# A change to a kernel

A Trainium2 kernel in raw Bass. Each change is traced through the code before it is run; then its result is given, and at the end why.

## The inputs

From the reference program:

~~~python
kernel_name = 'mk_adaln_d1_jaxref_r4_0fc955'
~~~

The reference program's inputs, by name, type and shape:

~~~text
L0_attn_x: float32 [2, 2048, 256]
L0_attn_ln_w: float32 [256]
L0_attn_ln_b: float32 [256]
L0_attn_f_W_in: float32 [1024, 256]
L0_attn_f_W_conv: float32 [512, 4]
L0_attn_f_b_conv: float32 [512]
L0_attn_f_W_x: float32 [48, 512]
L0_attn_f_W_dt: float32 [512, 16]
L0_attn_f_b_dt: float32 [512]
L0_attn_f_A_log: float32 [512, 16]
L0_attn_f_D: float32 [512]
L0_attn_f_W_out: float32 [256, 512]
L0_attn_b_W_in: float32 [1024, 256]
L0_attn_b_W_conv: float32 [512, 4]
L0_attn_b_b_conv: float32 [512]
L0_attn_b_W_x: float32 [48, 512]
L0_attn_b_W_dt: float32 [512, 16]
L0_attn_b_b_dt: float32 [512]
L0_attn_b_A_log: float32 [512, 16]
L0_attn_b_D: float32 [512]
L0_attn_b_W_out: float32 [256, 512]
L0_ffn_gate_w: float32 [8, 256]
L0_ffn_w1: float32 [8, 256, 256]
L0_ffn_b1: float32 [8, 256]
L0_ffn_w2: float32 [8, 256, 256]
L0_ffn_b2: float32 [8, 256]
L0_ffn_w3: float32 [8, 256, 256]
L0_ffn_b3: float32 [8, 256]
L0_ffn_sw1: float32 [512, 256]
L0_ffn_sw2: float32 [512, 256]
L0_ffn_sw3: float32 [256, 512]
L0_c: float32 [2, 256]
L0_wmod: float32 [256, 1536]
~~~

## The kernel

This version passes the check below. Parts that the changes do not touch are left out, as marked.

~~~python
from contextlib import ExitStack
import concourse.bass as bass
from concourse import mybir
ALU = mybir.AluOpType
ACT = mybir.ActivationFunctionType
AX_X = mybir.AxisListType.X
F32 = mybir.dt.float32
BF16 = mybir.dt.bfloat16
P = 128
BATCH, SEQ, DM = 2, 2048, 256
DI = 2 * DM
DS = 16
DR = DM // 16
TAPS = 4
HALO = TAPS - 1
TB = 512
NBLK = BATCH * SEQ // TB
SEG = SEQ // TB
NT = TB // P
KD = DM // P
NC = DI // P
GN = 4
NG = DS // GN
UNITS = NC * NG
STEPS = 2 * NBLK
NE = 8
BIG = 3.4e38
EPS = 1e-5
ROWS = 2 * DS
G_USES = (
    [("weight", e) for e in range(4)] + [("T", 0), ("weight", 4), ("weight", 5), ("gate", 0), ("weight", 6), ("weight", 7)],
    [("mask", e) for e in range(4)] + [("T", 1)] + [("mask", e) for e in (4, 5, 6, 7)] + [("wmT", 1)])
G_FIRST = ([("T", 0), ("gate", 0)], [("T", 1), ("wmT", 1)])
H_USES = 2 * NE + NC
Y_USES = 2 * NE
ROUTE = 10
STEP_USES = (
    [("out", 0, 0), ("out", 1, 1), ("xp", 0, 0), ("xp", 1, 1), ("xp", 2, 0), ("xp", 3, 1)]
    + [("z", c, c % 2) for c in range(NC)]
    + [("xdbl", 0, 0), ("dt", 0, 1), ("dt", 1, 0), ("dt", 2, 1), ("dt", 3, 0)])
XP_AT = [(5, 0), (5, 2), (7, 1), (8, 0)]
DT_AT = [(12, 0), (12, 2), (13, 0), (13, 2)]
FIRST_USES = [u for u in STEP_USES if u[0] in ("xp", "xdbl", "dt")]
def uses_of_step(step):
    if step == -1:
        return FIRST_USES
    if step == STEPS:
        return [u for u in STEP_USES if u[0] == "out"]
    own = [u for u in STEP_USES if u[0] in ("out", "z")]
    uses = own if step == STEPS - 1 else STEP_USES
    return [u for u in uses if u[0] != "out"] if step == 0 else uses
def bank_use(step, kind, index):
    bank = [u[2] for u in STEP_USES if u[:2] == (kind, index)][0]
    of_bank = lambda uses: [u[:2] for u in uses if u[2] == bank]
    if isinstance(step, int):
        return bank, (sum(len(of_bank(uses_of_step(k))) for k in range(-1, step))
                      + of_bank(uses_of_step(step)).index((kind, index)))
    mine = of_bank(STEP_USES)
    return bank, len(of_bank(FIRST_USES)) - 1 + len(mine) * step + mine.index((kind, index))
def mixer_and_experts(nc, A, out):
    with ExitStack() as top:
        sem = lambda name: top.enter_context(nc.semaphore(name))
        dram = lambda name, shape: nc.dram_tensor(name, shape, F32, kind="Internal").ap()
# ... lines 64 to 67 left out
        psum = top.enter_context(nc.psum_tensor("psum", [P, 8, TB], F32))
        keep = lambda name, shape, dt=F32: top.enter_context(nc.sbuf_tensor(name, shape, dt))
# ... lines 70 to 73 left out
        sb2 = lambda name, shape, dt=F32: mix.enter_context(nc.sbuf_tensor(name, shape, dt))
# ... lines 75 to 80 left out
        b_conv = sb2("b_conv", [P, 2, NC])
        b_dt = sb2("b_dt", [P, 2, NC])
        d_skip = sb2("d_skip", [P, 2, NC])
        limits = sb2("limits", [P, NBLK, 2])
        pre = ExitStack()
        sb1 = lambda name, shape, dt=F32: pre.enter_context(nc.sbuf_tensor(name, shape, dt))
# ... lines 87 to 94 left out
        X = sb1("X", [P, NBLK * NT, DM])
        H = sb1("H", [P, NBLK * NT, DM])
        stats = sb1("stats", [P, NBLK * NT, 6])
        mv = sb1("mv", [P, 2, NBLK * NT, 2])
        var_eps = sb1("var_eps", [P, 2, NBLK * NT])
        rstd = sb1("rstd", [P, 2, NBLK * NT])
        minus_half = sb1("minus_half", [P, SEG * NT])
        xnT_out = sb1("xnT_out", [P, 2, KD, TB])
        pre.close()
        xnT = sb2("xnT", [P, 2, KD, TB])
        xc = sb2("xc", [P, 2, NC, TB])
        dt = sb2("dt", [P, 2, NC, TB])
        sp_tmp = sb2("sp_tmp", [P, 2, TB])
        t_blk = sp_tmp[:, :, :].rearrange("p a b -> p (a b)")
        xp = sb2("xp", [P, 2, TB + HALO])
        halo = sb2("halo", [P, 2, NC, HALO])
        limit_now = sb2("limit_now", [P, 2, 2])
        sz = sb2("sz", [P, NC, TB])
        b_wide = sb2("b_wide", [P, 2, DS, TB])
        dbu = sb2("dbu", [P, 2, GN, TB])
        hst = sb2("hst", [P, 4, GN, TB])
        state = sb2("state", [P, 2, UNITS * GN])
        x_dbl = sb2("x_dbl", [48, TB])
        mix.close()
        PS_A, PS_U, PS_Y, PS_P = 0, 4, 5, 6
        ffn = ExitStack()
        sb3 = lambda name, shape, dt_=F32: ffn.enter_context(nc.sbuf_tensor(name, shape, dt_))
# ... lines 122 to 190 left out
        bank_free = [sem("bank_free0"), sem("bank_free1")]
        xp_head = sem("xp_head")
        xp_body = sem("xp_body")
        halo_saved = sem("halo_saved")
        conv_step = sem("conv_step")
        conv_done = sem("conv_done")
        xc_done = sem("xc_done")
        bc_stored = sem("bc_stored")
        rows_loaded = [[sem(f"rows_loaded{k}{g}") for g in range(NG)] for k in range(2)]
        sp_step = sem("sp_step")
        sp_done = sem("sp_done")
        dt_done = sem("dt_done")
        dtu_done = sem("dtu_done")
        exp_done = sem("exp_done")
        mult_done = sem("mult_done")
        scan_done = sem("scan_done")
        limit_set = sem("limit_set")
        prod_done = sem("prod_done")
        state_saved = sem("state_saved")
# ... lines 210 to 252 left out
        def meet(eng, n):
            eng.drain().then_inc(phase, 1)
            eng.wait_ge(phase, 5 * n)
        def time_order(ap, backward):
            return ap[:, ::-1] if backward else ap
        def wait_apart(eng):
            eng.sem_inc(waited, 1)
        def filled(eng, S, kind, index):
            bank, before = bank_use(S, kind, index)
            eng.wait_ge(bank_full[bank], before + 1)
            return PS_P + bank
        def drained(eng, S, kind, index):
            bank, before = bank_use(S, kind, index)
            eng.wait_ge(bank_free[bank], before + 1)
        def rows_ready(eng, is_c, g, q):
            eng.wait_ge(rows_loaded[is_c][g], 16 * (q + 1))
        def take_bank(pe, S, kind, index):
            bank, before = bank_use(S, kind, index)
            if not (isinstance(before, int) and before == 0):
                pe.wait_ge(bank_free[bank], before)
            return bank
        def run_steps(eng, step):
            step(0, 0, 0)
            step(0, 1, 1)
            with eng.Fori(1, NBLK - 1) as i:
                step(i, 0, 2 * i)
                step(i, 1, 2 * i + 1)
            step(NBLK - 1, 0, STEPS - 2)
            step(NBLK - 1, 1, STEPS - 1)
        def is_first(q):
            return isinstance(q, int) and q == 0
        def is_last(q):
            return isinstance(q, int) and q == STEPS - 1
        def run_blocks(eng, body):
            body(0, 0)
            body(1, 1)
            with eng.Fori(1, NBLK // 2 - 1) as k:
                for half in range(2):
                    body(half, 2 * k + half)
            body(0, NBLK - 2)
            body(1, NBLK - 1)
        def g_count(i, kind, index, bank):
            if isinstance(i, int) and i == -1:
                return G_FIRST[bank].index((kind, index))
            uses = G_USES[bank]
            if isinstance(i, int) and i == NBLK - 1:
                uses = [u for u in uses if u not in G_FIRST[bank]]
            return len(G_FIRST[bank]) + len(G_USES[bank]) * i + uses.index((kind, index))
        def g_bank(kind, index):
            return {"T": index, "gate": 0, "weight": 0, "mask": 1, "wmT": 1}[kind]
        def g_filled(eng, i, kind, index):
            bank = g_bank(kind, index)
            eng.wait_ge(g_full[bank], g_count(i, kind, index, bank) + 1)
        def g_drained(eng, i, kind, index):
            bank = g_bank(kind, index)
            eng.wait_ge(g_free[bank], g_count(i, kind, index, bank) + 1)
        def g_take(pe, i, kind, index):
            bank = g_bank(kind, index)
            before = g_count(i, kind, index, bank)
            if not (isinstance(before, int) and before == 0):
                pe.wait_ge(g_free[bank], before)
        @block.sync
        def _(sp):
# ... lines 316 to 344 left out
            def block_of(i, D):
                if D == 0:
                    return i
                return (i // SEG) * SEG + (SEG - 1 - i % SEG)
            def load_xnT(i, D):
                wait_apart(sp)
                sp.dma_start(xnT[:, D].rearrange("p k t -> p (k t)"),
                             xnT_dram[bass.ds(block_of(i, D), 1)].rearrange("k p n -> (k p) n")
                             ).then_inc(xnT_loaded[D], 16)
            def store_rows(q, D):
                drained(sp, q - 1, "xdbl", 0)
                sp.dma_start(bc_dram[D].rearrange("a (r t) -> (a r) t", r=ROWS), x_dbl[0:ROWS, :]
                             ).then_inc(bc_stored, 16)
            def spread_rows(is_c, g, q, D):
                if g == 0 and not is_c:
                    sp.wait_ge(bc_stored, 16 * (q + 1))
                    wait_apart(sp)
                if not is_first(q):
                    sp.wait_ge(prod_done if is_c else mult_done, UNITS * (q - 1) + UNITS - NG + g + 1)
                at = (DS * is_c + GN * g) * TB
                sp.dma_start(b_wide[:, is_c, g * GN:(g + 1) * GN, :].rearrange("p n t -> p (n t)"),
                             bc_dram[D, :, at:at + GN * TB].broadcast_to((P, GN * TB))
                             ).then_inc(rows_loaded[is_c][g], 16)
            def spread_first_rows(q, D):
                store_rows(q, D)
                for is_c, g in ((0, 0), (0, 1), (0, 2), (1, 0), (0, 3), (1, 1)):
                    spread_rows(is_c, g, q, D)
            def load_sum(i, D, q):
                if not is_first(q):
                    sp.wait_ge(t_stored, 16 * q)
                    wait_apart(sp)
                sp.wait_ge(dt_done, NC * (q + (1 if is_last(q) else 2)))
                wait_apart(sp)
                sp.dma_start(t_blk, t_dram[bass.ds(block_of(i, D), 1)].rearrange("k p n -> (k p) n")
                             ).then_inc(t_loaded, 16)
            def store_sum(i, D, q):
                drained(sp, q + 1, "out", 1)
                wait_apart(sp)
                sp.dma_start(t_dram[bass.ds(block_of(i, D), 1)].rearrange("k p n -> (k p) n"), t_blk
                             ).then_inc(t_stored, 16)
            load_xnT(0, 0)
            load_xnT(0, 1)
            spread_first_rows(0, 0)
            def step(i, D, q):
                before = (i if D else i - 1, 1 - D, q - 1)
                if not is_first(q):
                    load_sum(*before)
                for g in (2, 3):
                    spread_rows(1, g, q, D)
                if not is_first(q):
                    store_sum(*before)
                if not (isinstance(q, int) and q + 2 >= STEPS):
                    filled(sp, q, "z", 3)
                    load_xnT(i + 1, D)
                if not is_last(q):
                    spread_first_rows(q + 1, 1 - D)
            run_steps(sp, step)
            load_sum(NBLK - 1, 1, STEPS - 1)
            store_sum(NBLK - 1, 1, STEPS - 1)
            sp.wait_ge(t_stored, 16 * STEPS)
            meet(sp, 2)
            for dst, name in ((gate, "gate"), (fmod, None)):
                sp.dma_start(dst[:], mod_dram if name is None else A[name]).then_inc(f_gate_loaded, 16)
            def load_block(i):
                wait_apart(sp)
                sp.dma_start(xin[:].rearrange("p t d -> p (t d)"),
                             A["x"][bass.ds(i, 1)].rearrange("k p n -> (k p) n")).then_inc(f_in, 16)
                sp.dma_start(tin[:].rearrange("p t d -> p (t d)"),
                             t_dram[bass.ds(i, 1)].rearrange("k p n -> (k p) n")).then_inc(f_in, 16)
# ... lines 414 to 417 left out
            def store_block(i, half):
                sp.wait_ge(f_o, i + 1)
                wait_apart(sp)
                sp.dma_start(out[bass.ds(i, 1)].rearrange("k p n -> (k p) n"),
                             o_blk[:, half].rearrange("p t d -> p (t d)")).then_inc(f_out[half], 16)
# ... lines 423 to 434 left out
        def _(pool):
            nc.gpsimd.memset(ident[:], 0.0).then_inc(consts, 1)
            nc.gpsimd.memset(row_pick32[:], 0.0).then_inc(consts, 1)
            nc.gpsimd.memset(minus_half[:], -0.5).then_inc(consts, 1)
            pool.wait_ge(consts, 3)
            nc.gpsimd.affine_select(out=ident[:], in_=ident[:], compare_op=ALU.not_equal, fill=1.0,
                                    base=0, pattern=[[-1, P]], channel_multiplier=1).then_inc(consts, 1)
            for part in range(3):
                nc.gpsimd.affine_select(out=row_pick32[:], in_=row_pick32[:], compare_op=ALU.not_equal,
                                        fill=1.0, base=-32 * part, pattern=[[-1, 32]],
                                        channel_multiplier=1).then_inc(consts, 1)
                pool.wait_ge(consts, 5 + part)
            nc.gpsimd.tensor_copy(row_pick[:], row_pick32[:]).then_inc(consts, 1)
            for k in range(NBLK):
                bound = 0.0 if k % SEG == SEG - 1 else BIG
                nc.gpsimd.memset(limits[:, k, 0:1], bound).then_inc(consts, 1)
                nc.gpsimd.memset(limits[:, k, 1:2], -bound).then_inc(consts, 1)
            pool.wait_ge(consts, 8 + 2 * NBLK)
            span = SEG * NT
            for ln in range(2):
                for b in range(BATCH):
                    n = ln * BATCH + b
                    pool.wait_ge(p1_var, n + 1)
                    nc.gpsimd.tensor_tensor(rstd[:, ln, b * span:(b + 1) * span],
                                            var_eps[:, ln, b * span:(b + 1) * span], minus_half[:],
                                            ALU.pow).then_inc(p1_rstd, 1)
                if ln == 0:
                    for b in range(BATCH):
                        with pool.Fori(0, SEG) as s:
                            pool.wait_ge(p1_scaled, s + (b * SEG + 1))
                            Hb = H[:, bass.ds(s * NT + b * span, NT), :]
                            nc.gpsimd.tensor_tensor(Hb, Hb, mod[:, b, 0:1, :].broadcast_to((P, NT, DM)),
                                                    ALU.add).then_inc(h_done, 1)
            meet(pool, 1)
            nc.gpsimd.memset(state[:], 0.0).then_inc(zeroed, 1)
            nc.gpsimd.memset(halo[:], 0.0).then_inc(zeroed, 1)
            def set_limit(i, D):
                nc.gpsimd.tensor_copy(limit_now[:, D:D + 1, :], limits[:, bass.ds(i, 1), :]).then_inc(limit_set, 1)
            def clamp(dst, src, D, signal):
                nc.gpsimd.tensor_scalar(dst, src, limit_now[:, D, 0:1], limit_now[:, D, 1:2],
                                        ALU.min, ALU.max).then_inc(signal, 1)
            def save_halo(c, D, q):
                pool.wait_ge(limit_set, q + 1)
                drained(pool, q - 1, "xp", c)
                wait_apart(pool)
                edge = slice(TB, TB + HALO) if D == 0 else slice(0, HALO)
                clamp(halo[:, D, c, :], xp[:, c % 2, edge], D, halo_saved)
            def add_dt(c, D, q):
                pool.wait_ge(sp_done, NC * q + c + 1)
                nc.gpsimd.tensor_tensor(dt[:, D, c, :], dt[:, D, c, :], sp_tmp[:, c % 2, :],
                                        ALU.add).then_inc(dt_done, 1)
            def unit(u, D, q):
                g = u % NG
                U = UNITS * q + u
                last = TB - 1 if D == 0 else 0
                h = hst[:, u % 4, :, :]
                pool.wait_ge(scan_done, GN * U + GN)
                wait_apart(pool)
                clamp(state[:, D, u * GN:(u + 1) * GN].rearrange("p (a b) -> p a b", b=1),
                      h[:, :, last:last + 1], D, state_saved)
                rows_ready(pool, 1, g, q)
                pool.wait_ge(state_saved, U + 1)
                nc.gpsimd.tensor_tensor(h, h, b_wide[:, 1, g * GN:(g + 1) * GN, :],
                                        ALU.mult).then_inc(prod_done, 1)
            set_limit(0, 0)
            pool.wait_ge(zeroed, 2)
            for c in range(NC):
                save_halo(c, 0, 0)
            for c in range(NC):
                add_dt(c, 0, 0)
            def step(i, D, q):
                for t in range(UNITS):
                    ahead = not is_last(q)
                    if ahead and t == 2:
                        set_limit(i + D, 1 - D)
                    if ahead and t in (6, 7, 8, 9):
                        save_halo(t - 6, 1 - D, q + 1)
                    if ahead and t in (13, 14):
                        add_dt(2 * (t - 13), 1 - D, q + 1)
                    if t > 0:
                        unit(t - 1, D, q)
                    elif not is_first(q):
                        unit(UNITS - 1, 1 - D, q - 1)
                    if ahead and t in (13, 14):
                        add_dt(2 * (t - 13) + 1, 1 - D, q + 1)
            run_steps(pool, step)
            unit(UNITS - 1, 1, STEPS - 1)
            meet(pool, 2)
            nc.gpsimd.memset(minus_half3[:], -0.5).then_inc(f_const, 1)
            nc.gpsimd.memset(lower[:], 1.0).then_inc(f_const, 1)
            pool.wait_ge(f_const, 2)
            nc.gpsimd.affine_select(out=lower[:], in_=lower[:], compare_op=ALU.is_gt, fill=0.0, base=0,
                                    pattern=[[1, NE], [-1, NE]], channel_multiplier=0).then_inc(f_const, 1)
            pool.wait_ge(f_gate_loaded, 32)
            def mod_row(n, j):
                return fmod[:, bass.ds(n // SEG, 1), j:j + 1, :].rearrange(
                    "p a b d -> p (a b) d").broadcast_to((P, NT, DM))
            def norm_power(n):
                pool.wait_ge(f_var, n + 1)
                nc.gpsimd.tensor_tensor(frstd[:], fvar[:], minus_half3[:], ALU.pow).then_inc(f_rstd, 1)
            def norm_shift(n):
                pool.wait_ge(f_scaled, n + 1)
                nc.gpsimd.tensor_tensor(h2[:], h2[:], mod_row(n, 1), ALU.add).then_inc(f_h2, 1)
            def add_expert(e, half, i):
                pool.wait_ge(f_prod, 2 * NE * i + 2 * e + 2)
                if e > 1:
                    pool.wait_ge(f_y, (NE - 1) * i + e - 1)
                nc.gpsimd.tensor_tensor(y[:, half], y[:, half], prod[:, e % 2], ALU.add).then_inc(f_y, 1)
            def add_residual(half, i):
                pool.wait_ge(f_o_mul, 2 * i + 2)
                nc.gpsimd.tensor_tensor(o_blk[:, half], o_blk[:, half], x1[:, half], ALU.add).then_inc(f_o, 1)
            def body(half, i):
                ahead = not (isinstance(i, int) and i == NBLK - 1)
                for e in range(1, NE):
                    if ahead and e == 1:
                        norm_power(i + 1)
                    add_expert(e, half, i)
                    if ahead and e == 2:
                        norm_shift(i + 1)
                add_residual(half, i)
# ... lines 555 to 558 left out
        def _(act):
# ... lines 560 to 569 left out
            act.wait_ge(w_loaded, 16 * 9)
            nc.scalar.activation(neg_a[:], neg_a[:], ACT.Exp).then_inc(neg_a_done, 1)
            def copy_xnT(k):
                for half in range(2):
                    for kd in range(KD):
                        act.wait_ge(xnT_full, k * 4 + 2 * half + kd + 1)
                        if not isinstance(k, int):
                            act.wait_ge(xnT_stored[half], 16 * k)
                        nc.scalar.activation(xnT_out[:, half, kd, :], psum[:, 2 * half + kd, :], ACT.Identity,
                                             scale=ln_w[:, kd:kd + 1], bias=ln_b[:, kd:kd + 1]
                                             ).then_inc(xnT_copied, 1)
# ... lines 581 to 584 left out
            def copy_xp(c, D, q):
# ... lines 586 to 588 left out
                if c == 0 and not (isinstance(q, int) and q < 2):
                    filled(act, q - 1, "out", 1)
                edge = slice(0, HALO) if D == 0 else slice(TB, TB + HALO)
                body_ = slice(HALO, HALO + TB) if D == 0 else slice(0, TB)
                nc.scalar.activation(xp[:, c % 2, edge], halo[:, D, c, :], ACT.Copy).then_inc(xp_head, 1)
                bank = filled(act, q - 1, "xp", c)
                nc.scalar.activation(xp[:, c % 2, body_], psum[:, bank, :], ACT.Copy).then_inc(xp_body, 1)
                nc.scalar.activation(xc[:, D, c, :], psum[:, bank, :], ACT.Copy,
                                     scale=w_conv[:, D, c, HALO:TAPS]).then_inc(bank_free[bank - PS_P], 1)
            def silu_z(c, q):
                if not is_first(q):
                    act.wait_ge(yg_done, NC * q)
                bank = filled(act, q, "z", c)
                nc.scalar.activation(sz[:, c, :], psum[:, bank, :], ACT.Silu).then_inc(bank_free[bank - PS_P], 1)
            def silu_xc(c, D, q):
                act.wait_ge(conv_done, NC * q + c + 1)
                nc.scalar.activation(xc[:, D, c, :], xc[:, D, c, :], ACT.Silu,
                                     bias=b_conv[:, D, c:c + 1]).then_inc(xc_done, 1)
            def copy_x_dbl(q):
                if not is_first(q):
                    act.wait_ge(bc_stored, 16 * q)
                bank = filled(act, q - 1, "xdbl", 0)
                nc.scalar.activation(x_dbl[:], psum[0:48, bank, :], ACT.Copy).then_inc(bank_free[bank - PS_P], 1)
            def softplus(c, D, q):
                if not (isinstance(q, int) and q == 0 and c < 2):
                    act.wait_ge(dt_done, NC * q + c - 1)
                if isinstance(q, int) and q < 2:
                    pass
                else:
                    act.wait_ge(t_stored, 16 * (q - 1))
                bank = filled(act, q - 1, "dt", c)
                tmp = sp_tmp[:, c % 2, :]
                nc.scalar.activation(dt[:, D, c, :], psum[:, bank, :], ACT.Relu,
                                     bias=b_dt[:, D, c:c + 1]).then_inc(sp_step, 1)
                nc.scalar.activation(tmp, psum[:, bank, :], ACT.Abs,
                                     bias=b_dt[:, D, c:c + 1]).then_inc(bank_free[bank - PS_P], 1)
                drained(act, q - 1, "dt", c)
                nc.scalar.activation(tmp, tmp, ACT.Exp, scale=-1.0).then_inc(sp_step, 1)
                act.wait_ge(sp_step, 2 * (NC * q + c) + 2)
                nc.scalar.activation(tmp, tmp, ACT.Ln, bias=1.0).then_inc(sp_done, 1)
            def decay(u, n, D, q):
                c, g = divmod(u, NG)
                K = GN * (UNITS * q + u) + n
                if g == 0 and n == 0:
                    act.wait_ge(dt_done, NC * q + c + 1)
                if not (isinstance(K, int) and K < GN):
                    act.wait_ge(scan_done, K - GN + 1)
                nc.scalar.activation(psum[:, PS_A + n, :], dt[:, D, c, :], ACT.Exp,
                                     scale=neg_a[:, D, c, g * GN + n:g * GN + n + 1]).then_inc(exp_done, 1)
            act.wait_ge(zeroed, 2)
            for c in range(NC):
                copy_xp(c, 0, 0)
            for c in range(NC):
                silu_xc(c, 0, 0)
            copy_x_dbl(0)
            for c in range(NC):
                softplus(c, 0, 0)
            def step(i, D, q):
                for t in range(UNITS):
                    for n in range(GN):
                        if (t, n) == (10, 1):
                            silu_z(0, q)
                            silu_z(1, q)
                            if not is_last(q):
                                for c in range(NC):
                                    silu_xc(c, 1 - D, q + 1)
                            silu_z(2, q)
                            silu_z(3, q)
                        decay(t, n, D, q)
                        if is_last(q):
                            continue
                        if (t, n) in XP_AT:
                            copy_xp(XP_AT.index((t, n)), 1 - D, q + 1)
                        if (t, n) == (11, 1):
                            copy_x_dbl(q + 1)
                        if (t, n) in DT_AT:
                            softplus(DT_AT.index((t, n)), 1 - D, q + 1)
            run_steps(act, step)
            meet(act, 2)
            def h2_transposed(n, half):
                for kd in range(KD):
                    g_filled(act, n - 1, "T", kd)
                    nc.scalar.activation(h2T[:, half, kd, :], psum[:, kd, :], ACT.Copy).then_inc(g_free[kd], 1)
            def exp_scores(n):
                g_drained(act, n - 1, "gate", 0)
                nc.scalar.activation(score[:], score[:], ACT.Exp).then_inc(f_exp, 1)
            def route_hi(n, half):
                g_filled(act, n - 1, "wmT", 1)
                nc.scalar.activation(wm3[0:16, half, :], psum[0:16, 1, :], ACT.Copy).then_inc(f_whi, 1)
            def route_mid(n, half):
                g_drained(act, n - 1, "wmT", 1)
                nc.scalar.activation(wm_mid[:], wm_r[:], ACT.Copy).then_inc(f_wmid, 1)
                nc.scalar.activation(wm3[32:48, half, :], wm_r[:], ACT.Copy).then_inc(f_wmid, 1)
            def mask_row(e, i):
                if not (isinstance(i, int) and i == 0 and e < 2):
                    act.wait_ge(f_m3, 2 * (NE * i + e - 2) + 2)
                g_filled(act, i, "mask", e)
                nc.scalar.activation(mask_wide[:, e % 2, :], psum[:, 1, :], ACT.Copy).then_inc(g_free[1], 1)
            def silu_h1(e, i):
                for hc in range(2):
                    act.wait_ge(f_h1_full, H_USES * i + 2 * e + hc + 1)
                    if not (isinstance(i, int) and i == 0 and e < 2):
                        act.wait_ge(f_x2_full, Y_USES * i + 2 * e - 2)
                    nc.scalar.activation(h1[:, e % 2, hc, :], psum[:, 2 + hc, :], ACT.Silu,
                                         bias=b1[:, e, hc:hc + 1]).then_inc(f_h1, 1)
            def silu_shared(c, i):
                act.wait_ge(f_h1_full, H_USES * i + 2 * NE + c + 1)
                if not (isinstance(i, int) and i == 0 and c < 2):
                    act.wait_ge(f_sh_u, NC * i + c - 1)
                nc.scalar.activation(g_silu[:, c % 2, :], psum[:, 2 + c % 2, :], ACT.Silu).then_inc(f_h1, 1)
# ... lines 699 to 723 left out
        def _(dve):
# ... lines 725 to 741 left out
            def normalise(dst, src, ln, tile):
                nc.vector.tensor_scalar(dst[:, bass.ds(tile, 1), :].rearrange("p a n -> p (a n)"),
                                        src[:, bass.ds(tile, 1), :].rearrange("p a n -> p (a n)"),
                                        mv[:, ln, bass.ds(tile, 1), 0:1].rearrange("p a n -> p (a n)"),
                                        rstd[:, ln, bass.ds(tile, 1)],
                                        ALU.subtract, ALU.mult).then_inc(p1_norm, 1)
# ... lines 748 to 786 left out
            def conv(c, D, q):
                S = q - 1
                drained(dve, S, "xp", c)
                src = xp[:, c % 2, :]
                dst = xc[:, D, c, :]
                for j in range(HALO):
                    at = j if D == 0 else HALO - j
                    if j > 0:
                        dve.wait_ge(conv_step, (HALO - 1) * (NC * q + c) + j)
                    nc.vector.scalar_tensor_tensor(dst, src[:, at:at + TB], w_conv[:, D, c, j:j + 1], dst,
                                                   ALU.mult, ALU.add
                                                   ).then_inc(conv_step if j < HALO - 1 else conv_done, 1)
            def add_skip(c, D, q):
                dve.wait_ge(unit_summed, UNITS * q + NG * (c + 1))
                nc.vector.scalar_tensor_tensor(xc[:, D, c, :], xc[:, D, c, :], d_skip[:, D, c:c + 1],
                                               psum[:, PS_Y, :], ALU.mult, ALU.add).then_inc(y_skip, 1)
            def gate_y(c, D, q):
                dve.wait_ge(y_skip, NC * q + c + 1)
                drained(dve, q, "z", c)
                nc.vector.tensor_tensor(xc[:, D, c, :], xc[:, D, c, :], sz[:, c, :], ALU.mult
                                        ).then_inc(yg_done, 1)
            def add_out(S):
                dve.wait_ge(t_loaded, 16 * S)
                for b in range(2):
                    bank = filled(dve, S, "out", b)
                    dst = t_blk[:, b * TB:(b + 1) * TB]
                    nc.vector.tensor_tensor(dst, dst, psum[:, bank, :], ALU.add
                                            ).then_inc(bank_free[bank - PS_P], 1)
            def multiply(u, D, q):
                c, g = divmod(u, NG)
                U = UNITS * q + u
                if g == 0:
                    dve.wait_ge(dt_done, NC * q + c + 1)
                    dve.wait_ge(xc_done, NC * q + c + 1)
                    if not (isinstance(U, int) and U == 0):
                        dve.wait_ge(mult_done, U)
                    nc.vector.tensor_tensor(psum[:, PS_U, :], dt[:, D, c, :], xc[:, D, c, :], ALU.mult
                                            ).then_inc(dtu_done, 1)
                    dve.wait_ge(dtu_done, NC * q + c + 1)
                rows_ready(dve, 0, g, q)
                if not (isinstance(U, int) and U < 2):
                    dve.wait_ge(scan_done, GN * (U - 1))
                nc.vector.tensor_tensor(dbu[:, u % 2, :, :],
                                        psum[:, PS_U:PS_U + 1, :].broadcast_to((P, GN, TB)),
                                        b_wide[:, 0, g * GN:(g + 1) * GN, :], ALU.mult).then_inc(mult_done, 1)
            def scans(u, D, q):
                U = UNITS * q + u
                dve.wait_ge(mult_done, U + 1)
                if not (isinstance(U, int) and U < 4):
                    dve.wait_ge(unit_summed, U - 3)
                for n in range(GN):
                    dve.wait_ge(exp_done, GN * U + n + 1)
                    nc.vector.tensor_tensor_scan(
                        time_order(hst[:, u % 4, n, :], D), time_order(psum[:, PS_A + n, :], D),
                        time_order(dbu[:, u % 2, n, :], D), state[:, D, u * GN + n:u * GN + n + 1],
                        ALU.mult, ALU.add).then_inc(scan_done, 1)
# ... lines 843 to 846 left out
            def step(i, D, q):
                for t in range(UNITS):
                    if t == 2 and not is_first(q):
                        add_skip(3, 1 - D, q - 1)
                        gate_y(3, 1 - D, q - 1)
                    if t == 4 and not is_first(q):
                        add_out(q)
                    if t in (6, 10, 14):
                        add_skip((t - 6) // 4, D, q)
                    if t in (11, 12, 15):
                        gate_y({11: 0, 12: 1, 15: 2}[t], D, q)
                    if t + 1 < UNITS:
                        multiply(t + 1, D, q)
                    elif not is_last(q):
                        multiply(0, 1 - D, q + 1)
                    scans(t, D, q)
                    if is_last(q):
                        continue
                    if 5 <= t < 9:
                        conv(t - 5, 1 - D, q + 1)
            run_steps(dve, step)
            add_skip(3, 1, STEPS - 1)
            gate_y(3, 1, STEPS - 1)
            add_out(STEPS)
            meet(dve, 2)
            nc.vector.memset(wm3[:], 0.0).then_inc(wm3_zeroed, 1)
            dve.wait_ge(f_gate_loaded, 32)
            def mod_row(n, j):
                return fmod[:, bass.ds(n // SEG, 1), j:j + 1, :].rearrange(
                    "p a b d -> p (a b) d").broadcast_to((P, NT, DM))
# ... lines 877 to 892 left out
            def norm_apply(n, half):
                dve.wait_ge(f_rstd, n + 1)
                if not (isinstance(n, int) and n == 0):
                    for kd in range(KD):
                        g_filled(dve, n - 2, "T", kd)
                for tt in range(NT):
                    nc.vector.tensor_scalar(h2[:, tt, :], x1[:, half, tt, :], fmv[:, tt, 0:1], frstd[:, tt:tt + 1],
                                            ALU.subtract, ALU.mult).then_inc(f_norm, 1)
                dve.wait_ge(f_norm, NT * (n + 1))
                nc.vector.tensor_tensor(h2[:], h2[:], mod_row(n, 2), ALU.mult).then_inc(f_scaled, 1)
            def shift_logits(n):
                g_filled(dve, n - 1, "gate", 0)
                logits = psum[:, 0, 0:NT * NE].rearrange("p (t e) -> p t e", t=NT)
                nc.vector.tensor_reduce(fmax[:], logits, axis=AX_X, op=ALU.max).then_inc(f_route, 1)
                dve.wait_ge(f_route, ROUTE * n + 1)
                nc.vector.tensor_tensor(score[:], logits,
                                        fmax[:].rearrange("p (t a) -> p t a", a=1).broadcast_to((P, NT, NE)),
                                        ALU.subtract).then_inc(g_free[0], 1)
            def top_two(n):
                count = [ROUTE * n + 1]
                def chain(ins):
                    ins.then_inc(f_route, 1)
                    count[0] = count[0] + 1
                    dve.wait_ge(f_route, count[0])
# ... lines 917 to 933 left out
            def route_r1(n, half):
                dve.wait_ge(f_whi, n + 1)
                g_filled(dve, n - 1, "wmT", 1)
                nc.vector.tensor_tensor(wm_r[:], psum[0:16, 1, :], wm3[0:16, half, :], ALU.subtract
                                        ).then_inc(g_free[1], 1)
            def route_lo(n, half):
                dve.wait_ge(f_wmid, 2 * n + 2)
                nc.vector.tensor_tensor(wm3[64:80, half, :], wm_r[:], wm_mid[:], ALU.subtract).then_inc(f_wlo, 1)
            def scale_in(e, half, i):
                g_filled(dve, i, "weight", e)
                if not (isinstance(i, int) and i == 0 and e < 2):
                    dve.wait_ge(f_x3_full, H_USES * i + 2 * e - (2 if e > 1 else 2 + NC))
                nc.vector.tensor_tensor(xs[:, e % 2], h2T[:, half], psum[:, 0:1, :].broadcast_to((P, KD, TB)),
                                        ALU.mult).then_inc(g_free[0], 1)
            def gate_x3(e, half, i):
                g_drained(dve, i, "mask", e)
                for c in range(KD):
                    dve.wait_ge(f_x3_full, H_USES * i + 2 * e + c + 1)
                    nc.vector.scalar_tensor_tensor(m3[:, e % 2, c, :], psum[:, 4 + c, :], b3[:, e, c:c + 1],
                                                   mask_wide[:, e % 2, :], ALU.add, ALU.mult).then_inc(f_m3, 1)
# ... lines 954 to 966 left out
            def shared(c, i):
                dve.wait_ge(f_h1, H_USES * i + 2 * NE + c + 1)
                dve.wait_ge(f_x3_full, H_USES * i + 2 * NE + c + 1)
                if not (isinstance(i, int) and i == 0):
                    dve.wait_ge(f_o_full, 2 * i)
                nc.vector.tensor_tensor(u_sh[:, c, :], g_silu[:, c % 2, :], psum[:, 4 + c % 2, :], ALU.mult
                                        ).then_inc(f_sh_u, 1)
            def scale_out(half, i, k):
                for b in range(2):
                    dve.wait_ge(f_o_full, 2 * i + b + 1)
                    if k is not None:
                        dve.wait_ge(f_out[half], 16 * k)
                    row = fmod[:, bass.ds(i // SEG, 1), 3:4, :].rearrange(
                        "p a b d -> p (a b) d").broadcast_to((P, 2, DM))
                    nc.vector.tensor_tensor(o_blk[:, half, 2 * b:2 * b + 2, :],
                                            psum[:, 6 + b, :].rearrange("p (t d) -> p t d", t=2), row,
                                            ALU.mult).then_inc(f_o_mul, 1)
# ... lines 984 to 1016 left out
        def _(pe):
# ... lines 1018 to 1026 left out
            def transpose_xn(k):
                for half in range(2):
                    pe.wait_ge(p1_norm, NBLK * NT + k * 2 * NT + half * NT + NT)
                    if k > 0:
                        pe.wait_ge(xnT_copied, k * 4 + 2 * half - 2)
                    for kd in range(KD):
                        for tt in range(NT):
                            ins = nc.tensor.transpose(
                                psum[:, 2 * half + kd, tt * P:(tt + 1) * P],
                                X[:, (2 * k + half) * NT + tt, kd * P:(kd + 1) * P], ident[:])
                        ins.then_inc(xnT_full, 1)
# ... lines 1038 to 1040 left out
            def project_x(c, D, q):
                if c == 0:
                    n = q // 2 + 1 if isinstance(q, int) else (q - D) // 2 + 1
                    pe.wait_ge(xnT_loaded[D], 16 * n)
                bank = take_bank(pe, q - 1, "xp", c)
                for k in range(KD):
                    ins = nc.tensor.matmul(psum[:, PS_P + bank, :], w_in[:, D, k, c * P:(c + 1) * P],
                                           xnT[:, D, k, :], start=(k == 0), stop=(k == KD - 1))
                ins.then_inc(bank_full[bank], 1)
            def project_z(c, D, q):
                bank = take_bank(pe, q, "z", c)
                for k in range(KD):
                    ins = nc.tensor.matmul(psum[:, PS_P + bank, :], w_in[:, D, k, DI + c * P:DI + (c + 1) * P],
                                           xnT[:, D, k, :], start=(k == 0), stop=(k == KD - 1))
                ins.then_inc(bank_full[bank], 1)
            def project_out(D, S):
                pe.wait_ge(yg_done, NC * S)
                for b in range(2):
                    bank = take_bank(pe, S, "out", b)
                    for half in range(2):
                        tok = slice((2 * b + half) * P, (2 * b + half + 1) * P)
                        for c in range(NC):
                            ins = nc.tensor.matmul(psum[:, PS_P + bank, half * DM:(half + 1) * DM],
                                                   xc[:, D, c, tok], w_out[:, D, c, :],
                                                   start=(c == 0), stop=(c == NC - 1))
                    ins.then_inc(bank_full[bank], 1)
            def project_xdbl(D, q):
                pe.wait_ge(xc_done, NC * (q + 1))
                bank = take_bank(pe, q - 1, "xdbl", 0)
                for c in range(NC):
                    ins = nc.tensor.matmul(psum[0:48, PS_P + bank, :], w_x[:, D, c, :], xc[:, D, c, :],
                                           start=(c == 0), stop=(c == NC - 1))
                ins.then_inc(bank_full[bank], 1)
            def project_dt(c, D, q):
                drained(pe, q - 1, "xdbl", 0)
                bank = take_bank(pe, q - 1, "dt", c)
                nc.tensor.matmul(psum[:, PS_P + bank, :], w_dt[32:48, D, c * P:(c + 1) * P], x_dbl[32:48, :],
                                 start=True, stop=True).then_inc(bank_full[bank], 1)
            def sum_state(u, n, D, q):
                c, g = divmod(u, NG)
                U = UNITS * q + u
                if n == 0:
                    pe.wait_ge(prod_done, U + 1)
                    if g == 0 and not (isinstance(U, int) and U == 0):
                        pe.wait_ge(y_skip, NC * q + c)
                ins = nc.tensor.matmul(psum[:, PS_Y, :], ident[:], hst[:, u % 4, n, :],
                                       start=(g == 0 and n == 0), stop=(g == NG - 1 and n == GN - 1))
                if n == GN - 1:
                    ins.then_inc(unit_summed, 1)
            pe.wait_ge(w_out_done, 2)
            for c in range(NC):
                project_x(c, 0, 0)
            project_xdbl(0, 0)
            for c in range(NC):
                project_dt(c, 0, 0)
            def step(i, D, q):
                for t in range(UNITS):
                    for n in range(GN):
                        if t == 3 and n == 0 and not is_first(q):
                            project_out(1 - D, q)
                        if t == 8 and n in (1, 3):
                            project_z(n // 2, D, q)
                        if not is_last(q):
                            if t in (4, 6) and n in (1, 3):
                                project_x(t - 4 + n // 2, 1 - D, q + 1)
                            if (t, n) == (10, 2):
                                project_xdbl(1 - D, q + 1)
                            if t in (11, 12) and n in (1, 3):
                                project_dt(2 * (t - 11) + n // 2, 1 - D, q + 1)
                        if t >= 2:
                            sum_state(t - 2, n, D, q)
                        elif not is_first(q):
                            sum_state(UNITS + t - 2, n, 1 - D, q - 1)
                    if t == 9:
                        project_z(2, D, q)
                        project_z(3, D, q)
            run_steps(pe, step)
            for u in (UNITS - 2, UNITS - 1):
                for n in range(GN):
                    sum_state(u, n, 1, STEPS - 1)
            project_out(1, STEPS)
            meet(pe, 2)
            def transpose_h2(n):
                pe.wait_ge(f_h2, n + 1)
                for kd in range(KD):
                    g_take(pe, n - 1, "T", kd)
                    for tt in range(NT):
                        ins = nc.tensor.transpose(psum[:, kd, tt * P:(tt + 1) * P],
                                                  h2[:, tt, kd * P:(kd + 1) * P], ident[:])
                    ins.then_inc(g_full[kd], 1)
            def router(n, half):
                for kd in range(KD):
                    g_drained(pe, n - 1, "T", kd)
                g_take(pe, n - 1, "gate", 0)
                for tt in range(NT):
                    for kd in range(KD):
                        ins = nc.tensor.matmul(psum[:, 0, tt * NE:(tt + 1) * NE],
                                               h2T[:, half, kd, tt * P:(tt + 1) * P], gate[:, kd, :],
                                               start=(kd == 0), stop=(kd == KD - 1))
                ins.then_inc(g_full[0], 1)
            def transpose_wm(n):
                pe.wait_ge(f_wm, n + 1)
                g_take(pe, n - 1, "wmT", 1)
                for tt in range(NT):
                    ins = nc.tensor.transpose(psum[0:16, 1, tt * P:(tt + 1) * P], wm[:, tt, :], ident[:])
                ins.then_inc(g_full[1], 1)
            def spread_weight(e, half, i):
                if e == 0:
                    pe.wait_ge(f_wlo, i + 1)
                for bank, kind in ((0, "weight"), (1, "mask")):
                    g_take(pe, i, kind, e)
                    m = NE * bank + e
                    nc.tensor.matmul(psum[:, bank, :], row_pick[:, m:m + 1].broadcast_to((96, P)),
                                     wm3[:, half, :], start=True, stop=True).then_inc(g_full[bank], 1)
            def matrix(dst, w, c, src):
                for k in range(KD):
                    ins = nc.tensor.matmul(dst, w[:, k, c * P:(c + 1) * P], src[:, k, :],
                                           start=(k == 0), stop=(k == KD - 1))
                return ins
# ... lines 1160 to 1218 left out
def on_partitions(w):
    return w.reshape(w.shape[0] // P, P, *w.shape[1:]).swapaxes(0, 1)
# ... lines 1221 to 1249 left out
def kernel(**inputs):
# ... lines 1251 to 1255 left out
    aps = {name: nc.dram_tensor(f"in_{name}", v.shape, mybir.dt.from_np(v.dtype), kind="ExternalInput").ap()
           for name, v in arrays.items()}
    out = nc.dram_tensor("out_x", (NBLK, P, NT * DM), F32, kind="ExternalOutput").ap()
# ... lines 1259 to 1263 left out
~~~

## The check

Each version is built for the chip and then run in the instruction-level simulator with its race detector on. The run must end, and the outputs must be finite and agree with the reference within bounds. A version can fail by a data race, a semaphore race, a deadlock, NaN or inf, wrong values, a read of memory that it has not written, or a refusal by the build. The simulator fills memory that was never written with NaN and refuses most reads of bytes that still belong to an earlier tile.

## Change 1, to the kernel above

~~~diff
--- before.py
+++ after.py
@@ -36,8 +36,8 @@
 ROUTE = 10
 STEP_USES = (
     [("out", 0, 0), ("out", 1, 1), ("xp", 0, 0), ("xp", 1, 1), ("xp", 2, 0), ("xp", 3, 1)]
-    + [("z", c, c % 2) for c in range(NC)]
-    + [("xdbl", 0, 0), ("dt", 0, 1), ("dt", 1, 0), ("dt", 2, 1), ("dt", 3, 0)])
+    + [("z", 0, 0), ("z", 1, 1)]
+    + [("xdbl", 0, 0), ("dt", 0, 1), ("dt", 1, 0), ("dt", 2, 1), ("dt", 3, 0), ("z", 2, 1), ("z", 3, 0)])
 XP_AT = [(5, 0), (5, 2), (7, 1), (8, 0)]
 DT_AT = [(12, 0), (12, 2), (13, 0), (13, 2)]
 FIRST_USES = [u for u in STEP_USES if u[0] in ("xp", "xdbl", "dt")]
@@ -104,8 +104,8 @@
         xnT = sb2("xnT", [P, 2, KD, TB])
         xc = sb2("xc", [P, 2, NC, TB])
         dt = sb2("dt", [P, 2, NC, TB])
-        sp_tmp = sb2("sp_tmp", [P, 2, TB])
-        t_blk = sp_tmp[:, :, :].rearrange("p a b -> p (a b)")
+        sp_tmp = sb2("sp_tmp", [P, NC, TB])
+        t_blk = sp_tmp[:, 0:2, :].rearrange("p a b -> p (a b)")
         xp = sb2("xp", [P, 2, TB + HALO])
         halo = sb2("halo", [P, 2, NC, HALO])
         limit_now = sb2("limit_now", [P, 2, 2])
@@ -197,7 +197,8 @@
         xc_done = sem("xc_done")
         bc_stored = sem("bc_stored")
         rows_loaded = [[sem(f"rows_loaded{k}{g}") for g in range(NG)] for k in range(2)]
-        sp_step = sem("sp_step")
+        sp_relu = sem("sp_relu")
+        sp_exp = sem("sp_exp")
         sp_done = sem("sp_done")
         dt_done = sem("dt_done")
         dtu_done = sem("dtu_done")
@@ -373,7 +374,7 @@
                 if not is_first(q):
                     sp.wait_ge(t_stored, 16 * q)
                     wait_apart(sp)
-                sp.wait_ge(dt_done, NC * (q + (1 if is_last(q) else 2)))
+                sp.wait_ge(dt_done, NC * (q + 1) + (0 if is_last(q) else 2))
                 wait_apart(sp)
                 sp.dma_start(t_blk, t_dram[bass.ds(block_of(i, D), 1)].rearrange("k p n -> (k p) n")
                              ).then_inc(t_loaded, 16)
@@ -393,11 +394,11 @@
                     spread_rows(1, g, q, D)
                 if not is_first(q):
                     store_sum(*before)
+                if not is_last(q):
+                    spread_first_rows(q + 1, 1 - D)
                 if not (isinstance(q, int) and q + 2 >= STEPS):
                     filled(sp, q, "z", 3)
                     load_xnT(i + 1, D)
-                if not is_last(q):
-                    spread_first_rows(q + 1, 1 - D)
             run_steps(sp, step)
             load_sum(NBLK - 1, 1, STEPS - 1)
             store_sum(NBLK - 1, 1, STEPS - 1)
@@ -480,8 +481,8 @@
                 edge = slice(TB, TB + HALO) if D == 0 else slice(0, HALO)
                 clamp(halo[:, D, c, :], xp[:, c % 2, edge], D, halo_saved)
             def add_dt(c, D, q):
-                pool.wait_ge(sp_done, NC * q + c + 1)
-                nc.gpsimd.tensor_tensor(dt[:, D, c, :], dt[:, D, c, :], sp_tmp[:, c % 2, :],
+                pool.wait_ge(sp_done, q + 1)
+                nc.gpsimd.tensor_tensor(dt[:, D, c, :], dt[:, D, c, :], sp_tmp[:, c, :],
                                         ALU.add).then_inc(dt_done, 1)
             def unit(u, D, q):
                 g = u % NG
@@ -509,14 +510,14 @@
                         set_limit(i + D, 1 - D)
                     if ahead and t in (6, 7, 8, 9):
                         save_halo(t - 6, 1 - D, q + 1)
-                    if ahead and t in (13, 14):
-                        add_dt(2 * (t - 13), 1 - D, q + 1)
+                    if t in (0, 1) and not is_first(q):
+                        add_dt(2 + t, D, q)
                     if t > 0:
                         unit(t - 1, D, q)
                     elif not is_first(q):
                         unit(UNITS - 1, 1 - D, q - 1)
-                    if ahead and t in (13, 14):
-                        add_dt(2 * (t - 13) + 1, 1 - D, q + 1)
+                    if ahead and t in (14, 15):
+                        add_dt(t - 14, 1 - D, q + 1)
             run_steps(pool, step)
             unit(UNITS - 1, 1, STEPS - 1)
             meet(pool, 2)
@@ -610,22 +611,20 @@
                 bank = filled(act, q - 1, "xdbl", 0)
                 nc.scalar.activation(x_dbl[:], psum[0:48, bank, :], ACT.Copy).then_inc(bank_free[bank - PS_P], 1)
             def softplus(c, D, q):
-                if not (isinstance(q, int) and q == 0 and c < 2):
-                    act.wait_ge(dt_done, NC * q + c - 1)
-                if isinstance(q, int) and q < 2:
-                    pass
-                else:
+                if c == 0 and not is_first(q):
+                    act.wait_ge(dt_done, NC * q)
+                if c == 0 and not (isinstance(q, int) and q < 2):
                     act.wait_ge(t_stored, 16 * (q - 1))
                 bank = filled(act, q - 1, "dt", c)
-                tmp = sp_tmp[:, c % 2, :]
                 nc.scalar.activation(dt[:, D, c, :], psum[:, bank, :], ACT.Relu,
-                                     bias=b_dt[:, D, c:c + 1]).then_inc(sp_step, 1)
-                nc.scalar.activation(tmp, psum[:, bank, :], ACT.Abs,
+                                     bias=b_dt[:, D, c:c + 1]).then_inc(sp_relu, 1)
+                nc.scalar.activation(sp_tmp[:, c, :], psum[:, bank, :], ACT.Abs,
                                      bias=b_dt[:, D, c:c + 1]).then_inc(bank_free[bank - PS_P], 1)
                 drained(act, q - 1, "dt", c)
-                nc.scalar.activation(tmp, tmp, ACT.Exp, scale=-1.0).then_inc(sp_step, 1)
-                act.wait_ge(sp_step, 2 * (NC * q + c) + 2)
-                nc.scalar.activation(tmp, tmp, ACT.Ln, bias=1.0).then_inc(sp_done, 1)
+                nc.scalar.activation(sp_tmp[:, c, :], sp_tmp[:, c, :], ACT.Exp, scale=-1.0).then_inc(sp_exp, 1)
+            def softplus_log(q):
+                act.wait_ge(sp_exp, NC * (q + 1))
+                nc.scalar.activation(sp_tmp[:], sp_tmp[:], ACT.Ln, bias=1.0).then_inc(sp_done, 1)
             def decay(u, n, D, q):
                 c, g = divmod(u, NG)
                 K = GN * (UNITS * q + u) + n
@@ -643,6 +642,7 @@
             copy_x_dbl(0)
             for c in range(NC):
                 softplus(c, 0, 0)
+            softplus_log(0)
             def step(i, D, q):
                 for t in range(UNITS):
                     for n in range(GN):
@@ -652,6 +652,7 @@
                             if not is_last(q):
                                 for c in range(NC):
                                     silu_xc(c, 1 - D, q + 1)
+                        if (t, n) == (14, 3):
                             silu_z(2, q)
                             silu_z(3, q)
                         decay(t, n, D, q)
@@ -663,6 +664,8 @@
                             copy_x_dbl(q + 1)
                         if (t, n) in DT_AT:
                             softplus(DT_AT.index((t, n)), 1 - D, q + 1)
+                        if (t, n) == (13, 3):
+                            softplus_log(q + 1)
             run_steps(act, step)
             meet(act, 2)
             def h2_transposed(n, half):
@@ -853,13 +856,15 @@
                         add_out(q)
                     if t in (6, 10, 14):
                         add_skip((t - 6) // 4, D, q)
-                    if t in (11, 12, 15):
-                        gate_y({11: 0, 12: 1, 15: 2}[t], D, q)
+                    if t in (11, 12):
+                        gate_y(t - 11, D, q)
                     if t + 1 < UNITS:
                         multiply(t + 1, D, q)
                     elif not is_last(q):
                         multiply(0, 1 - D, q + 1)
                     scans(t, D, q)
+                    if t == 15:
+                        gate_y(2, D, q)
                     if is_last(q):
                         continue
                     if 5 <= t < 9:
@@ -1098,8 +1103,8 @@
                     for n in range(GN):
                         if t == 3 and n == 0 and not is_first(q):
                             project_out(1 - D, q)
-                        if t == 8 and n in (1, 3):
-                            project_z(n // 2, D, q)
+                        if t in (8, 13) and n in (1, 3):
+                            project_z(2 * (t == 13) + n // 2, D, q)
                         if not is_last(q):
                             if t in (4, 6) and n in (1, 3):
                                 project_x(t - 4 + n // 2, 1 - D, q + 1)
@@ -1111,9 +1116,6 @@
                             sum_state(t - 2, n, D, q)
                         elif not is_first(q):
                             sum_state(UNITS + t - 2, n, 1 - D, q - 1)
-                    if t == 9:
-                        project_z(2, D, q)
-                        project_z(3, D, q)
             run_steps(pe, step)
             for u in (UNITS - 2, UNITS - 1):
                 for n in range(GN):
~~~

### Trace

1. Hunks in order.
- `STEP_USES`: z2 moves to bank 1 and z3 to bank 0, both after dt3.
- `sp_tmp` becomes [P, NC, TB]; `t_blk` views rows 0:2.
- `sp_step` splits into `sp_relu` and `sp_exp`.
- `load_sum`: threshold becomes `NC * (q + 1)` plus 2, or plus 0 at the last.
- SP step: `spread_first_rows` now precedes the xnT load.
- `add_dt`: waits `sp_done` q+1, reads `sp_tmp[:, c]`; c=0,1 at t=14,15, c=2,3 at t=0,1 of the next step.
- ACT: guards only at c=0, one Ln over all of `sp_tmp`; silu_z 2,3 at (14,3).
- DVE: gate_y(2) after scans(15).
- PE: z2,z3 at (13,1),(13,3).

2. Bank order. Bank 0 is out0, xp0, xp2, z0, xdbl, dt1, dt3, z3 (8); bank 1 is out1, xp1, xp3, z1, dt0, dt2, z2 (7). PE issues out at t=3, xp at 4 and 6, z0,z1 at 8, xdbl at 10, dt at 11 and 12, then `project_z(2 * (t == 13) + n // 2, D, q)`, giving 2 and 3. ACT frees xdbl at (11,1), dt at (12,0) to (13,2), z2,z3 at (14,3). All three orders agree.

3. Does the register formula still match? Bank 0: FIRST_USES hold 5, step 0 holds 7, so step 1 starts at 12; `5 - 1 + 8*1` = 12. Bank 1: 4 + 6 = 10; `4 - 1 + 7` = 10. In the last step bank 0 is out0, z0, z3 and bank 1 is out1, z1, z2, counted by the integer branch. It matches.

4. Can PE and ACT block each other?
- dt2 at PE (12,1) needs dt0's free, ACT (12,0); dt3 needs dt1's, ACT (12,2).
- z2 at (13,1) needs dt2's free at ACT (13,0), behind decay(13,0), which needs scan 12.
- Scan 12 needs `unit_summed` U-3 = 9 within the step, units 0 to 8; PE at (13,1) has completed unit 10's issue.
- z3 at (13,3) needs dt3's free, ACT (13,2).
- ACT (14,3) then needs z3 filled; PE's intervening sums are of unit 11, whose prod needs scan 11.
- DVE gate_y(2) needs z2 freed at (14,3), which precedes only decay(14,3) and later.

Scans(14) awaits that decay, but gate_y(2) stands after scans(15). No cycle.

5. The next step's start. DVE t=15 runs `multiply(0, 1 - D, q + 1)` before scans(15), needing `dt_done` 4(q+1)+1. Pool gives it at t=14 after unit(13), which needs scan 13, already issued. The Ln at ACT (13,3) follows softplus(3) at (13,2) and waits on `sp_exp` 4(q+2), all four Exps. add_dt(1) follows unit(14). add_dt(2) and add_dt(3) come at t=0,1; decay and multiply for c=2 ask for 4q+3 only at unit 8. For q=0 all four adds run in the prologue, and the test `not is_first(q)` avoids a repeat. At the last q, t=0,1 still run and the ahead pair does not, so `dt_done` ends at 64.

6. `t_blk` against `sp_tmp`. At step q, `load_sum` has argument q-1 and waits `dt_done` 4q+2: adds 0 and 1 of step q have read rows 0 and 1. Are adds 2,3 still reading what the DMA writes? They read rows 2,3, outside `sp_tmp[:, 0:2, :]`. The next softplus, argument q+1, waits `dt_done` 4(q+1) (rows 2,3 consumed) and `t_stored` 16q, which is this step's store. With q=1: load at `dt_done` 6, store makes 16, softplus(0,·,2) wants 8 and 16. The final load wants 64. The whole-buffer Ln is behind the same guards on ACT.

7. `sp_relu` is waited on by nothing printed. Can Pool read `dt` before the Relu lands? Pool waits `sp_done`, set by the Ln; the Relu precedes it on ACT. The Trainium skill says ScalarE's queue is strict FIFO, yet for VectorE it warns that a dependent next instruction can read stale tails. Here Abs follows Relu, ACT waits on Abs's completion by `drained(act, q - 1, "dt", c)`, runs Exp, and waits on Exp's completion before Ln. The Relu is therefore at least two instructions behind a waited completion in the same FIFO. Exp after Abs and Ln after Exp have direct waits. Closed by those waits.

8. SP order. `spread_first_rows(q+1)` needs xdbl freed (ACT 11), `mult_done` through unit 15 (DVE t=14) and `prod_done` through unit 13 (Pool t=14). None needs the coming xnT load, first used at PE t=4 of the next step. Step q+1's `load_sum` follows, wants add_dt(1) from Pool t=15, and serves add_out at DVE t=4. Rows (1,2) and (1,3) need prods 14 and 15; Pool does 15 at t=0 after add_dt(2), before unit(2) needs them at t=3. The load overwrites `xnT[:, D]` after z3 is filled. z3 is the last reader and matmuls complete in program order, so z2 in the other bank is covered.

9. `sz` and `xc`. silu_z(2) overwrites `sz[2]` behind `yg_done` 4q, all of the prior step's gates. gate_y order stays 0,1,2,3, with 3 at t=2 of the next step, waiting on z3's free. gate_y(2) needs `y_skip` 4q+3 from add_skip(2) at t=14. project_out's `yg_done` count remains exact. Each `bank_free` increment is separated by the bank handoff, so no wait can be met by a stranger's increment.

10. Space: growth is 4096 bytes per partition. The printed mixer buffers from `xnT` to `x_dbl` come to 178824. Allocations in left-out lines are estimated from their uses as float32: w_in 16384, w_out 8192, w_x 1536, w_dt 4096, neg_a 512, w_conv 128, ident 512, the pick rows 256 at most; small printed ones add 160. The total is about 210600 against about 208 KiB. It fits by about 2 KiB, though the hidden declarations leave some doubt. The Ln has 2048 elements, legal for ScalarE in SBUF.

11. One semaphore is added net. The full count lies partly in omitted lines; the printed names are below the 256 on the core, of which some are reserved. Omitted parts of copy_xp and combine are not judged.

12. No fault was found. The riskiest new access is the `load_sum` DMA over rows 0:2 while adds 2,3 are pending, closed by `NC * (q + 1) + (0 if is_last(q) else 2)` with the row split. The remaining doubt is space and unseen lines. The forecast is a pass.

Verdict before the run: it passes the check (chance of passing: 86 in 100).

### Result

The version passed the check.

## Why change 1 passed

A near version deadlocked:

~~~text
DeadlockException: Deadlock detected!
simulate(): machine quiescent with 42 timeline(s) still parked — deadlock:
  core 0 I-148: parked on SemWait { wait: SyncWait { sync_type: semaphore, id: 131, ant_name: Some("bank_free0"), wait_mode: sem_ge_imm, wait_value: Some(10), wait_reg: None }, receive_overhead_ns: 0 }
  core 0 I-2074: parked on SemWait { wait: SyncWait { sync_type: semaphore, id: 129, ant_name: Some("bank_full0"), wait_mode: sem_ge_imm, wait_value: Some(10), wait_reg: None }, receive_overhead_ns: 8 }
[cut]
~~~

From that version to this one (the hunks that bear on the fault; 3 others are left out):

~~~diff
--- before.py
+++ after.py
@@ -37,6 +37,6 @@
 STEP_USES = (
     [("out", 0, 0), ("out", 1, 1), ("xp", 0, 0), ("xp", 1, 1), ("xp", 2, 0), ("xp", 3, 1)]
-    + [("z", c, c % 2) for c in range(NC)]
-    + [("xdbl", 0, 0), ("dt", 0, 1), ("dt", 1, 0), ("dt", 2, 1), ("dt", 3, 0)])
+    + [("z", 0, 0), ("z", 1, 1)]
+    + [("xdbl", 0, 0), ("dt", 0, 1), ("dt", 1, 0), ("dt", 2, 1), ("dt", 3, 0), ("z", 2, 1), ("z", 3, 0)])
 XP_AT = [(5, 0), (5, 2), (7, 1), (8, 0)]
 DT_AT = [(12, 0), (12, 2), (13, 0), (13, 2)]
@@ -653,5 +653,5 @@
                                 for c in range(NC):
                                     silu_xc(c, 1 - D, q + 1)
-                        if (t, n) == (11, 2):
+                        if (t, n) == (14, 3):
                             silu_z(2, q)
                             silu_z(3, q)
@@ -864,4 +864,6 @@
                         multiply(0, 1 - D, q + 1)
                     scans(t, D, q)
+                    if t == 15:
+                        gate_y(2, D, q)
                     if is_last(q):
                         continue
@@ -1102,6 +1104,6 @@
                         if t == 3 and n == 0 and not is_first(q):
                             project_out(1 - D, q)
-                        if t == 8 and n in (1, 3):
-                            project_z(n // 2, D, q)
+                        if t in (8, 13) and n in (1, 3):
+                            project_z(2 * (t == 13) + n // 2, D, q)
                         if not is_last(q):
                             if t in (4, 6) and n in (1, 3):
~~~

The tightest place is the PSUM bank handoff around `project_xdbl`. In the near version `STEP_USES` puts z2 before xdbl in bank 0 and PE, by the starting kernel's lines (their hunk is not printed), issues z2 after t=9. ACT, however, runs `copy_x_dbl(q + 1)` at (11,1) and `silu_z(2, q)` only at (11,2).

At q=0, bank 0 has 5 first uses, then xp0, xp2, z0, z2. PE's xdbl therefore needs `bank_free0` 9, while ACT has freed only 8. ACT waits for `bank_full0` 10, the value in I-2074, likely `copy_x_dbl`. I-148 waits for `bank_free0` 10, the value in `drained(sp, q - 1, "xdbl", 0)`; it is likely SP's store or another `drained` waiter. PE's own park is not in the printed part. The cycle is PE to ACT to PE.

Now z2 and z3 stand after dt3 in the table, on PE at t=13 and on ACT at (14,3). The xdbl take needs 8, which `silu_z(0, q)` at (10,1) supplies. The original kernel was protected by running all four `silu_z` calls at (10,1), before the xdbl copy.

The rule comes from the code: uses of a bank must be issued by PE and drained by their readers (ACT, and DVE for `out`) in one order, the order of the table.

The trace in hindsight. Step 2 decided it: it lists both banks' uses, compares table, PE and ACT, and finds "All three orders agree". The near version breaks exactly that. Step 4 then follows the waits through z2, z3 and gate_y(2).

Recounted: 8 and 7 uses, starts 12 and 10, `dt_done` 6 and 8 at q=1, final 64, and 178824 bytes printed.

Step 12 names the `load_sum` DMA as riskiest; it is sound, but the near run failed at the bank order. Step 10's total of 210600 rests on estimated left-out allocations, and step 11 on an unseen semaphore count; the pass settles that both fit. Step 7's Relu ordering passed in the simulator; on a chip it is not run.

To carry over. When a change moves one use of a shared PSUM bank among engines, list that bank's uses in the count table, in PE's issue order and in the drain order of their readers (here ACT, and DVE for `out`), and check that all three agree. A drain placed after a wait for a later use of the same bank deadlocks.
